# Patch embedding, disentangled attention, routed second attention and feed-forward network

A Trainium2 kernel in raw Bass, and a series of changes to it. Each change is traced through the code, then its result is given.

The kernel embeds 64 images of 36 tokens, applies a first attention layer with relative position terms, a routed second attention and a feed-forward layer, each engine having its own instruction stream and counting semaphores ordering them. The first attention walks 32 image pairs: in trip `n` the tensor engine runs `scores(n)` into banks 0 to 2 or 3 to 5, `turn(n - 3)` into bank 6 and `blend(n - 4)` into bank 7. For each pair the vector engine adds the position term into one of the `NR` = 4 slots of `sring` and takes the row maximum, GpSimd subtracts it, the scalar engine takes the exponential, the vector engine forms the reciprocal sum and GpSimd multiplies by it. The scalar engine also drains bank 6 with `pt_copy` and bank 7 with `o_copy`. `keep_clock` issues products into columns 0:256 of bank 6 whose values nobody uses; they keep the tensor engine busy while it would otherwise wait.

## The inputs

The reference program's inputs, by name, type and shape:

~~~text
x: float32 [64, 3, 96, 96]
L0_tok_ln_gamma: float32 [3840]
L0_tok_ln_beta: float32 [3840]
L0_tok_W: float32 [192, 3840]
L0_tok_b: float32 [192]
L0_attn_Wq: float32 [192, 192]
L0_attn_bq: float32 [192]
L0_attn_Wk: float32 [192, 192]
L0_attn_bk: float32 [192]
L0_attn_Wv: float32 [192, 192]
L0_attn_bv: float32 [192]
L0_attn_rel_table: float32 [255, 192]
L0_attn_Wpk: float32 [192, 192]
L0_attn_bpk: float32 [192]
L0_attn_Wpq: float32 [192, 192]
L0_attn_bpq: float32 [192]
L0_attn_Wo: float32 [192, 192]
L0_attn_bo: float32 [192]
L0_ffn_g1: float32 [192]
L0_ffn_b1: float32 [192]
L0_ffn_g2: float32 [192]
L0_ffn_b2: float32 [192]
L0_ffn_Wr: float32 [192]
L0_ffn_br: float32 []
L0_ffn_Wq: float32 [192, 192]
L0_ffn_bq: float32 [192]
L0_ffn_Wk: float32 [192, 192]
L0_ffn_bk: float32 [192]
L0_ffn_Wv: float32 [192, 192]
L0_ffn_bv: float32 [192]
L0_ffn_Wo: float32 [192, 192]
L0_ffn_bo: float32 [192]
L0_ffn_Wm: float32 [192, 192]
L0_ffn_bm: float32 [192]
L0_ffn_W1: float32 [192, 768]
L0_ffn_bf1: float32 [768]
L0_ffn_W2: float32 [768, 192]
L0_ffn_bf2: float32 [192]
~~~

## The kernel

This version passes the check below. Parts that the changes do not touch are left out, as marked.

~~~python
from contextlib import ExitStack
import concourse.bass as bass
from concourse import mybir
F32 = mybir.dt.float32
ALU = mybir.AluOpType
ACT = mybir.ActivationFunctionType
AX = mybir.AxisListType
P = 128
B = 64
GRID = 6
T = GRID * GRID
D = 192
HALF = D // 2
H = 12
DH = D // H
FF = 4 * D
CH = 3
PATCH = 16
PDIM = PATCH * PATCH * 5 * CH
EPS = 1e-5
NT = B * T // P
TPR = NT // GRID
TOK = B * T
CHUNK = TPR * P
REL = 2 * T - 1
WIN = T + 1
NB = 12
NQ = NB // 2 + 1
ROW = CH * NQ * B
QW = NQ * B
GQ = 3
NR = 4
H3 = 3
GW = H3 * DH
OROWS = 64 + GW
HT_COLS = H * T
PAIRS = B // 2
NSEL = 5
SLOT = NSEL + 1
BIAS_ROWS = ["tok_b", "bv1", "bo1", "b1", "bm", "bo2", "bf2"]
COLS = ["bq1", "bk1", "bpk", "bpq", "bq2", "bk2", "g1", "b1", "g2", "b2", "bv2"]
WCH = 24
NMIX = 9
WRAW = WCH + 6
def build(nc, x, wtok, gam, bet, watt, wout, relt, wffn, w2, brow, col, bf1, br, cst, lower, out):
    with ExitStack() as ctx:
        def sb(name, shape):
            return ctx.enter_context(nc.sbuf_tensor(name, shape, F32))
        def sem(name):
            return ctx.enter_context(nc.semaphore(name))
# ... lines 51 to 59 left out
        bias = sb("bias", [P, len(BIAS_ROWS), D])
        cs = sb("cs", [P, 2 * P + 6 + 2 + 2 + 1 + T])
        colb = sb("colb", [HALF, 2 * len(COLS)])
        bf1s = sb("bf1s", [P, FF // P])
        brs = sb("brs", [P, 1])
        st = sb("st", [P, 128])
        ident = cs[:, 0:P]
        ident2 = cs[:, P:2 * P]
        hmask = cs[0:HALF, 2 * P:2 * P + 6]
        emask = cs[0:HALF, 2 * P + 6:2 * P + 8]
        sidem = cs[:, 2 * P + 8:2 * P + 10]
        imgc = cs[:, 2 * P + 10:2 * P + 11]
        rowc = cs[:, 2 * P + 11:2 * P + 11 + T]
        def brow_bc(name):
            return bias[:, BIAS_ROWS.index(name), :]
        def fcol(name, m):
            k = 2 * COLS.index(name) + m
            return colb[:, k:k + 1]
# ... lines 78 to 103 left out
        cring = ann[:, 0:4 * HT_COLS].rearrange("p (s n c) -> p s n c", s=2, n=2)
        sring = ann[:, 4 * HT_COLS:8 * HT_COLS].rearrange("p (s c) -> p s c", s=NR)
        ptr = arg[:, 0:800].rearrange("p (s k c) -> p s k c", s=2, k=4)
        vbd = arg[:, 1200:1200 + 8 * D].rearrange("p (s n o) -> p s n o", s=2, n=4)
        ot = aht[:, :].rearrange("p (m t b) -> p m t b", m=2, t=T)
        relts = arg[0:HALF, 0:4 * REL].rearrange("p (v m r) -> p v m r", v=2, m=2)
        pks = arg[0:HALF, 4 * REL:8 * REL].rearrange("p (v m r) -> p v m r", v=2, m=2)
        mx = st[:, 64:64 + NR * H].rearrange("p (s h) -> p s h", s=NR)
        rs = sb("rs", [P, NR, H])
        stats = sb("stats", [P, TPR, 6])
        mv = sb("mv", [P, TPR, 2])
# ... lines 115 to 120 left out
        FFC = 5 * D + 1 + FF
# ... lines 122 to 170 left out
        idx = ctx.enter_context(nc.sbuf_tensor("idx", [P, 4], mybir.dt.uint32))
# ... lines 172 to 175 left out
        bank = ctx.enter_context(nc.psum_tensor("bank", [P, 8, 512], F32))
        vd = nc.dram_tensor("v_scratch", [TOK, D], F32, kind="Internal").ap()
        v2d = nc.dram_tensor("v2_scratch", [TOK, D], F32, kind="Internal").ap()
        nd = nc.dram_tensor("normed_scratch", [TOK, D], F32, kind="Internal").ap()
        sd = nc.dram_tensor("chosen_scratch", [TOK, D], F32, kind="Internal").ap()
        cd = nc.dram_tensor("c_scratch", [B, T, HT_COLS], F32, kind="Internal").ap()
# ... lines 182 to 227 left out
        ring_zero = sem("ring_zero")
        pad_zero = sem("pad_rows_zero")
        sbank_zero = sem("sbank_zero")
        c_in = [sem("c_in0"), sem("c_in1")]
# ... lines 232 to 238 left out
        s_inv = sem("probs_inv")
        s_nrm = sem("probs_ready")
        pt_ps = sem("probsT_ps")
        pt_sb = sem("probsT_ready")
# ... lines 243 to 315 left out
        XCH = [(0, 1), (1, 3), (3, 5), (5, 7), (7, 9), (9, 11), (11, 12)]
        xv = xs
        def window(i):
            return [(a, 2 * i - 1 + a) for a in range(4) if 0 <= 2 * i - 1 + a < NB]
        def load_x(eng, k):
            r0, r1 = XCH[k]
            for h in range(2):
                eng.dma_start(xs[64 * h:64 * h + 64, r0:r1, :, 1 - h:NQ - h, :],
                              x[64 * h:64 * h + 64, r0:r1, :, :, :]).then_inc(s_x[k], 16)
        @block.sync
        def _(sp):
            sp.dma_start(gams[:, :], gam).then_inc(s_gb, 16)
            sp.dma_start(bets[:, :], bet).then_inc(s_gb, 16)
            def load_w(k):
                sp.dma_start(wraw[:, 6 * k:6 * k + 6, :], wtok[:, 6 * k:6 * k + 6, :]).then_inc(s_w[k], 16)
# ... lines 331 to 353 left out
            def load_c(g):
                if g >= 2:
                    sp.wait_ge(s_sum, 2 * g - 2)
                for ib in range(2):
                    sp.dma_start(cring[64 * ib:64 * ib + T, g % 2, :, :],
                                 cd[4 * g + ib:4 * g + ib + 3:2, :, :].rearrange("n i c -> i n c")
                                 ).then_inc(c_in[g % 2], 16)
            def load_v(g):
                if g >= 2:
                    sp.wait_ge(o_ps, 2 * g - 2)
                if g == 0:
                    sp.wait_ge(pad_zero, 1)
                for r in range(H3):
                    sp.dma_start(vbd[T * r:T * r + T, g % 2, :, :].rearrange("p n (k c) -> p (n k) c", c=GW)[:, :, r * DH:(r + 1) * DH],
                                 vd.rearrange("(t b) (k c) -> t (b k) c", b=B, c=GW)[:, 16 * g:16 * g + 16, r * DH:(r + 1) * DH]
                                 ).then_inc(v_in[g % 2], 16)
# ... lines 370 to 393 left out
            def load_chosen(i):
                if i >= 4:
                    sp.wait_ge(h2_ready, TPR * (i - 3))
                sp.dma_start(scr[:, TPR * (i % 4):TPR * (i % 4) + TPR, :],
                             sd[i * CHUNK:(i + 1) * CHUNK, :].rearrange("(n p) o -> p n o", p=P)).then_inc(sc_in[i % 4], 16)
# ... lines 399 to 408 left out
        def _(pe):
            def tok_product(n, a, r, first, last):
                k = 0
                for s in range(2):
                    for c in range(CH):
                        q0 = 2 * (n % TPR) + s
                        pe.matmul(bank[:, n % (2 * TPR), 0:D + 1], xs[:, r, c, q0:q0 + 2, :], wg[:, a, s, c, :],
                                  start=(first and k == 0), stop=(last and k == 2 * CH - 1))
                        k += 1
            def tok_squares(i):
                pe.wait_ge(ss_ready, i + 1)
                for n in range(TPR * i, TPR * i + TPR):
                    pe.matmul(bank[:, n % (2 * TPR), D + 8:D + 9], ssum[:, i % 2, n % TPR * P:n % TPR * P + P], ones[:, 0:1],
                              start=True, stop=True).then_inc(tok_ps, 1)
            def tok_row(i):
                rows = window(i)
# ... lines 425 to 433 left out
                else:
                    pe.wait_ge(wg_ready, 8)
                    for n in range(TPR * i, TPR * i + TPR):
# ... lines 437 to 440 left out
                        if n == TPR + 1:
                            pe.wait_ge(red_ready, 2)
                            for k in range(2):
                                mm = pe.matmul(bank[:, 6, k * D:(k + 1) * D], ones[:, :], red[:, k, :], start=True, stop=True)
                            mm.then_inc(swcb_ps, 1)
                tok_squares(i)
            def h_turn(n):
                pe.wait_ge(h_ready, n + 1)
                if n >= 2:
                    pe.wait_ge(ht_ready, n - 1)
                for m in range(2):
                    mm = pe.transpose(bank[0:HALF, 6 + n % 2, m * P:(m + 1) * P],
                                      nat[:, n, m * HALF:(m + 1) * HALF], ident)
                mm.then_inc(htr_ps, 1)
            pe.wait_ge(ones_set, 1)
# ... lines 456 to 464 left out
                        h_turn(n)
            for jj in range(TPR):
                h_turn(TPR * (GRID - 1) + jj)
            pe.wait_ge(s_wat, 32)
            pe.wait_ge(s_rel, 16)
            pe.wait_ge(h_ready, NT)
            for v in range(2):
                for m in range(2):
                    for kk in range(2):
                        mm = pe.matmul(bank[0:HALF, 0, (2 * v + m) * REL:(2 * v + m + 1) * REL],
                                       wat[:, 3 + v, kk, m * HALF:(m + 1) * HALF], relts[:, v, kk, :],
                                       start=(kk == 0), stop=(kk == 1))
            mm.then_inc(pk_ps, 1)
            pe.wait_ge(pk_sb, 1)
            for i in range(GRID):
                pe.wait_ge(ht_ready, TPR * (i + 1))
                for which in range(2):
                    for m in range(2):
                        u = 4 * i + 2 * which + m
                        if u >= 6:
                            o = u - 6
                            if o % 4 < 2:
                                pe.wait_ge(q_ready, 2 * (o // 4) + o % 4 + 1)
                            else:
                                pe.wait_ge(k_ready, 2 * (2 * (o // 4) + o % 4 - 2) + 2)
                        for kk in range(2):
                            mm = pe.matmul(bank[0:HALF, u % 6, 0:CHUNK], wat[:, which, kk, m * HALF:(m + 1) * HALF],
                                           ht[:, kk, i * CHUNK:(i + 1) * CHUNK], start=(kk == 0), stop=(kk == 1))
                        mm.then_inc(qk_ps, 1)
            pe.wait_ge(q_ready, 2 * GRID)
            pe.wait_ge(k_ready, 4 * GRID)
            pe.wait_ge(bd_ready, 4)
            for jp in range(T // 2):
                if jp >= 4:
                    pe.wait_ge(p2c_act, jp - 3)
                    pe.wait_ge(p2c_dve, jp - 3)
                dst = bank[:, jp % 4, 0:H * WIN].rearrange("p (g m e w) -> p g m e w", g=GQ, m=2, e=2)
                for m in range(2):
                    for e in range(2):
                        mm = pe.matmul(dst[:, :, m, e, :],
                                       ke[:, m, e, 2 * jp:2 * jp + 2, :].rearrange("p t b -> p (t b)"),
                                       bdt[:, 1, m, e:6:2, T - 2 - 2 * jp:T - 2 - 2 * jp + WIN],
                                       start=True, stop=True)
                mm.then_inc(p2c_ps, 1)
            for ip in range(T // 2):
                u = ip + T // 2
                if ip < 4:
                    pe.wait_ge(p2c_act, u - 3)
                    pe.wait_ge(p2c_dve, u - 3)
                else:
                    pe.wait_ge(c_ready, 2 * (ip - 3))
                dst = bank[:, u % 4, 0:H * WIN].rearrange("p (g m e w) -> p g m e w", g=GQ, m=2, e=2)
                for m in range(2):
                    mm = pe.matmul(dst[:, :, m, :, :],
                                   qt[:, m, 2 * ip:2 * ip + 2, :].rearrange("p t b -> p (t b)"),
                                   bdt[:, 0, m, :, T - 2 - 2 * ip:T - 2 - 2 * ip + WIN].rearrange("p (g e) w -> p g e w", e=2),
                                   start=True, stop=True)
                mm.then_inc(c2p_ps, 1)
            for n in range(NT):
                if n >= 2:
                    pe.wait_ge(vz_ready, n - 1)
                for kk in range(2):
                    mm = pe.matmul(bank[:, 6 + n % 2, 0:D], ht[:, kk, n * P:(n + 1) * P], wat[:, 2, kk, :],
                                   start=(kk == 0), stop=(kk == 1))
                mm.then_inc(v_ps, 1)
            def scores(n):
                if n >= 2:
                    pe.wait_ge(s_sum, n - 1)
                for m in range(2):
                    for ib in range(2):
                        for g in range(GQ):
                            mm = pe.matmul(bank[64 * ib:64 * ib + T, GQ * (n % 2) + g, m * 2 * T:(m + 1) * 2 * T],
                                           qt[32 * g:32 * g + 32, m, :, 2 * n + ib],
                                           ke[32 * g:32 * g + 32, m, :, :, 2 * n + ib], start=True, stop=True)
                mm.then_inc(s_ps, 1)
            def keep_clock(products):
                for _ in range(products):
                    pe.matmul(bank[:, 6, 0:2 * P], ident, cs[:, 0:2 * P], start=True, stop=True)
            def turn(n):
                if n:
                    pe.wait_ge(pt_sb, n)
                keep_clock(1)
                pe.wait_ge(s_nrm, n + 1)
                for k in range(4):
                    mm = pe.transpose(bank[0:H3 * T, 6, k * P:(k + 1) * P],
                                      sring[:, n % NR, k * H3 * T:(k + 1) * H3 * T], ident)
                mm.then_inc(pt_ps, 1)
            def blend(n):
                pe.wait_ge(pt_sb, n + 1)
                pe.wait_ge(v_in[n // 2 % 2], 48 * (n // 4 + 1))
                if n:
                    pe.wait_ge(o_sb, n)
                for ib in range(2):
                    for k in range(4):
                        r0, m = 64 * (k % 2), k // 2
                        mm = pe.matmul(bank[r0:r0 + GW, 7, (2 * m + ib) * T:(2 * m + ib + 1) * T],
                                       vbd[:, n // 2 % 2, 2 * (n % 2) + ib, k * GW:(k + 1) * GW],
                                       ptr[:, n % 2, k, 64 * ib:64 * ib + T], start=True, stop=True)
                mm.then_inc(o_ps, 1)
            pe.wait_ge(vz_ready, NT)
            keep_clock(8)
            pe.wait_ge(sbank_zero, 2)
            pe.wait_ge(c_ready, T)
            for n in range(PAIRS + 4):
                if n < PAIRS:
                    scores(n)
                if n < 3:
                    keep_clock((4, 5, 5)[n])
                if n == 3:
                    pe.wait_ge(pad_zero, 2)
                if 0 <= n - 3 < PAIRS:
                    turn(n - 3)
                if n >= 4:
                    blend(n - 4)
            def wo(i):
                for n in range(TPR * i, TPR * i + TPR):
                    if n >= 2:
                        pe.wait_ge(r_ready, n - 1)
                    for m in range(2):
                        mm = pe.matmul(bank[:, n % 2, 0:D], ot[:, m, 2 * n:2 * n + 2, :].rearrange("p t b -> p (t b)"),
                                       wos[:, m, :], start=(m == 0), stop=(m == 1))
                    mm.then_inc(wo_ps, 1)
            def n_turn(i):
                if i >= 2:
                    pe.wait_ge(nt_ready, 2 * (i - 1))
                for n in range(TPR * i, TPR * i + TPR):
                    pe.wait_ge(n_ready, n + 1)
                    for m in range(2):
                        mm = pe.transpose(bank[0:HALF, 4 + 2 * (i % 2) + m, n % TPR * P:n % TPR * P + P],
                                          norm[:, n, m * HALF:(m + 1) * HALF], ident)
                mm.then_inc(n_ps, 1)
            def v2_row(i):
                pe.wait_ge(nt_ready, 2 * (i + 1))
                for n in range(TPR * i, TPR * i + TPR):
                    if n >= 2:
                        pe.wait_ge(v2_ready, n - 1)
                    for kk in range(2):
                        mm = pe.matmul(bank[:, 2 + n % 2, 0:D + 1], nt_[:, kk, n * P:(n + 1) * P], wf[:, kk, WV:WV + D + 1],
                                       start=(kk == 0), stop=(kk == 1))
                    mm.then_inc(v2_ps, 1)
            pe.wait_ge(o_sb, PAIRS)
            for i in range(GRID + 3):
                if i < GRID:
                    wo(i)
                if 2 <= i < GRID + 2:
                    n_turn(i - 2)
                if i >= 3:
                    if i == 3:
                        pe.wait_ge(s_wf, 32)
                    v2_row(i - 3)
            for i in range(GRID):
                if i == 1:
                    pe.wait_ge(zz_ready, 1)
                    pe.matmul(bank[:, 6, 0:T], ident2, zz[:, :, :].rearrange("p e n -> p (e n)"),
                              start=True, stop=True).then_inc(z_ps, 1)
                for m in range(2):
                    u = 2 * i + m
                    if u >= 2:
                        pe.wait_ge(k2_ready, u - 1)
                    else:
                        pe.wait_ge(r_ready, NT)
                    for kk in range(2):
                        mm = pe.matmul(bank[0:HALF, u % 2, 0:CHUNK], wf[:, kk, WK + m * HALF:WK + (m + 1) * HALF],
                                       nt_[:, kk, i * CHUNK:(i + 1) * CHUNK], start=(kk == 0), stop=(kk == 1))
                    mm.then_inc(k2_ps, 1)
            def mix(n):
                if n == NMIX:
                    pe.wait_ge(pm_ready, 1)
                    pe.wait_ge(as_ready, 3)
                if n >= 2:
                    pe.wait_ge(x2_ready, n - 1)
                else:
                    pe.wait_ge(v2_ready, NT)
                for kk in range(2):
                    mm = pe.matmul(bank[:, 2 + n % 2, 0:D], nt_[:, kk, n * P:(n + 1) * P], wf[:, kk, WM:WM + D],
                                   start=(kk == 0), stop=(kk == 1))
                mm.then_inc(x2_ps, 1)
            for n in range(NMIX):
                mix(n)
            pe.wait_ge(oh_ready, 2)
            for m in range(2):
                pe.matmul(bank[0:HALF, 4 + m, SLOT * B:(SLOT + 1) * B], brow_bc("b1")[:, m * HALF:(m + 1) * HALF], wdiag,
                          start=True, stop=True)
            for m in range(2):
                for n in range(NT):
                    mm = pe.matmul(bank[0:HALF, 4 + m, NSEL * B:SLOT * B], norm[:, n, m * HALF:(m + 1) * HALF], pwd[:, n, :],
                                   start=(n == 0), stop=(n == NT - 1))
            pe.wait_ge(g_in, 48)
            for k in range(3):
                rows = P if k < 2 else B
                for m in range(2):
                    mm = pe.transpose(bank[0:HALF, 4 + m, k * P:k * P + rows], gsb[0:rows, k, m * HALF:(m + 1) * HALF],
                                      ident[0:rows, 0:rows])
            mm.then_inc(gt_ps, 1)
            pe.wait_ge(z_exp, 1)
# ... lines 660 to 673 left out
            for n in range(PAIRS):
                for ib in range(2):
                    for m in range(2):
                        q0 = 32 * (2 * ib + m)
                        mm = pe.matmul(bank[q0:q0 + 32, n // 12, n % 12 * T:n % 12 * T + T], qe[:, m, 2 * n + ib, :],
                                       kt[:, m, :, 2 * n + ib], start=True, stop=True)
                if n % 12 == 11 or n == PAIRS - 1:
                    mm.then_inc(l2_ps, 1)
            def turn2(k):
                pe.wait_ge(l2_ready, 2 * (k // 3 + 1))
                if k >= 2:
                    pe.wait_ge(t2_ready, k - 1)
                for n in range(4):
                    mm = pe.transpose(bank[0:W2X, 4 + k % 2, n * P:(n + 1) * P], s2x[:, 4 * k + n, :], ident)
                mm.then_inc(t2_ps, 1)
            def context(k):
                pe.wait_ge(t2_ready, k + 1)
                if k >= 2:
                    pe.wait_ge(c2_ready, 2 * (k - 1))
                for n in range(4):
                    for m in range(2):
                        c0 = (8 * m + 2 * n) * 32
                        mm = pe.matmul(bank[0:HALF, 6 + k % 2, c0:c0 + 64].rearrange("p (e c) -> p e c", e=2),
                                       vj[:, 4 * k + n, m * HALF:(m + 1) * HALF],
                                       pt2[:, k % 2, n, :].rearrange("p (e m c) -> p e m c", e=2, m=2)[:, :, m, :],
                                       start=True, stop=True)
                mm.then_inc(c2_ps, 1)
            pe.wait_ge(vj_in, 32)
# ... lines 702 to 717 left out
            def n2_turn(i):
                if i:
                    pe.wait_ge(n2t_ready, 2 * i)
                for n in range(TPR * i, TPR * i + TPR):
                    pe.wait_ge(n2_ready, n + 1)
                    for m in range(2):
                        mm = pe.transpose(bank[0:HALF, 2 + m, n % TPR * P:n % TPR * P + P],
                                          mrg[:, 2 + i % 2, n % TPR, m * HALF:(m + 1) * HALF], ident)
                mm.then_inc(n2_ps, 1)
            def ffn1(i):
                pe.wait_ge(n2t_ready, 2 * (i + 1))
                for k in range(FF // P):
                    u = 6 * i + k
                    if u >= 2:
                        pe.wait_ge(f1_ready, u - 1)
                    for kk in range(2):
                        mm = pe.matmul(bank[:, 4 + u % 2, 0:CHUNK], wf[:, kk, W1 + k * P:W1 + (k + 1) * P],
                                       nt_[:, kk, i * CHUNK:(i + 1) * CHUNK], start=(kk == 0), stop=(kk == 1))
                    mm.then_inc(f1_ps, 1)
            def ffn2(n):
                i, j = n // TPR, n % TPR
                pe.wait_ge(f1_ready, 6 * (i + 1))
                if n >= 2:
                    pe.wait_ge(y_ready, n - 1)
                for k in range(FF // P):
                    mm = pe.matmul(bank[:, 6 + n % 2, 0:D], hid[:, i % 3, k, j * P:(j + 1) * P], w2s[:, k, :],
                                   start=(k == 0), stop=(k == FF // P - 1))
                mm.then_inc(f2_ps, 1)
# ... lines 746 to 754 left out
        def _(dve):
# ... lines 756 to 761 left out
            def gained(k):
                dve.wait_ge(s_w[k], 16)
                scale = gams[:, 6 * k:6 * k + 6].unsqueeze(2).to_broadcast([P, 6, D])
                dst = wgf[:, 6 * k:6 * k + 6, 0:D] if k < 4 else wgc.rearrange("p a c o -> p (a c) o")
                return dve.tensor_tensor(dst, wraw[:, 6 * k:6 * k + 6, :], scale, ALU.mult)
            def centre_in(a):
                s0, s1 = wg[64:128, 1 + a, 0, :, 0:D], wg[0:64, 1 + a, 1, :, 0:D]
                dve.tensor_tensor(s0, s0, wgc[64:128, a, :, :], ALU.add).then_inc(wg_ready, 1)
                dve.tensor_tensor(s1, s1, wgc[0:64, a, :, :], ALU.add).then_inc(wg_ready, 1)
# ... lines 771 to 779 left out
            def channel_sum(r):
                dve.wait_ge(sq_ready, r + 1)
                dve.tensor_reduce(rsq[:, r % 6, :], sq[:, r % 2, :, :].rearrange("p c q -> p q c"), AX.X,
                                  ALU.add).then_inc(rsq_ready, 1)
            def window_squares(i):
                dve.wait_ge(eu_ready, i + 1)
                if i >= 2:
                    dve.wait_ge(tok_ps, TPR * (i - 1))
                dve.scalar_tensor_tensor(side1, esum[i % 2], sidem[:, 1:2], usum[i % 2], ALU.mult, ALU.add).then_inc(ss_part, 1)
                dve.scalar_tensor_tensor(esum[i % 2], esum[i % 2], sidem[:, 0:1], usum[i % 2], ALU.mult,
                                         ALU.add).then_inc(ss_part, 1)
                dve.wait_ge(ss_part, 2 * i + 2)
                dve.tensor_tensor(ssum[:, i % 2, :], side1[:, 0:CHUNK], esum[i % 2][:, B:B + CHUNK], ALU.add).then_inc(ss_ready, 1)
# ... lines 793 to 851 left out
            dve.wait_ge(bd_ready, 4)
            dve.memset(arg[:, :], 0.0).then_inc(pad_zero, 1)
            dve.wait_ge(tok_ps, NT)
            dve.memset(ann[:, :], 0.0).then_inc(ring_zero, 1)
# ... lines 856 to 863 left out
            def win(u, par, flip):
                w = bank[64 * par:64 * par + 64, u % 4, 0:H * WIN].rearrange("p (h w) -> p h w", w=WIN)
                return w[:, :, 1 - par:1 - par + T]
# ... lines 867 to 885 left out
            for k in range(3):
                dve.wait_ge(vz_out[k], 32)
            dve.memset(sring[96:128, :, :], 0.0).then_inc(pad_zero, 1)
            dve.wait_ge(pad_zero, 2)
            def v3(t):
                return t.rearrange("p (h j) -> p h j", j=T)
            def total(n):
                dve.wait_ge(s_exp, n + 1)
                dve.tensor_reduce(rs[0:100, n % NR, :], v3(sring[0:100, n % NR, :]), AX.X, ALU.add).then_inc(s_tot, 1)
                dve.wait_ge(s_tot, n + 1)
                dve.reciprocal(rs[0:100, n % NR, :], rs[0:100, n % NR, :]).then_inc(s_inv, 1)
            for n in range(PAIRS):
                dve.wait_ge(s_ps, n + 1)
                dve.wait_ge(c_in[n // 2 % 2], 32 * (n // 4 + 1))
                if n >= NR:
                    dve.wait_ge(pt_ps, n - NR + 1)
                def by_group(t):
                    return t.rearrange("p g (m c) -> p g m c", m=2)
                dve.tensor_tensor(sring[0:100, n % NR, :].rearrange("p (m g c) -> p g m c", m=2, g=GQ),
                                  by_group(bank[0:100, GQ * (n % 2):GQ * (n % 2) + GQ, 0:4 * T]),
                                  by_group(cring[0:100, n // 2 % 2, n % 2, :].rearrange("p (g c) -> p g c", g=GQ)),
                                  ALU.add).then_inc(s_sum, 1)
                dve.wait_ge(s_sum, n + 1)
                dve.tensor_reduce(mx[0:100, n % NR, :], v3(sring[0:100, n % NR, :]), AX.X, ALU.max).then_inc(s_max, 1)
                if n:
                    total(n - 1)
            total(PAIRS - 1)
            steps = [0]
            def step(ins):
                steps[0] += 1
                ins.then_inc(dve_step, 1)
            def settle():
                dve.wait_ge(dve_step, steps[0])
            def moments(k, i, src):
                for j in range(TPR):
                    step(dve.bn_stats(stats[:, j, :], src[:, TPR * i + j, :]))
                settle()
                for j in range(TPR):
                    step(dve.bn_aggr(lnb[:, k, TPR * i + j, 0:2], stats[:, j, :]))
                settle()
            def lnv(k, i, c):
                return lnb[:, k, TPR * i:TPR * i + TPR, c]
            def centre(k, dst, src, n, c=2):
                return dve.tensor_scalar(dst, src, lnb[:, k, n, 0:1], lnb[:, k, n, c:c + 1], ALU.subtract, ALU.mult)
            def resid(i):
                for n in range(TPR * i, TPR * i + TPR):
                    dve.wait_ge(wo_ps, n + 1)
                    dve.wait_ge(hb_ready, n + 1)
                    dve.tensor_tensor(nat[:, n, :], bank[:, n % 2, 0:D], nat[:, n, :], ALU.add).then_inc(r_ready, 1)
                dve.wait_ge(r_ready, TPR * (i + 1))
                moments(0, i, nat)
                dve.tensor_scalar(lnv(0, i, 2), lnv(0, i, 1), EPS, None, ALU.add).then_inc(ln_var, 1)
                dve.tensor_scalar(lnv(0, i, 3), lnv(0, i, 1), 1.0 + EPS, EPS * EPS, ALU.mult, ALU.add).then_inc(ln_var, 1)
            def n_norm(i):
                dve.wait_ge(ln_rstd, i + 1)
                for n in range(TPR * i, TPR * i + TPR):
                    centre(0, norm[:, n, :], nat[:, n, :], n, 3).then_inc(n_ready, 1)
                dve.scalar_tensor_tensor(nb1[:, TPR * i:TPR * i + TPR], lnv(0, i, 0), -1.0, lnv(0, i, 2), ALU.mult,
                                         ALU.mult).then_inc(nb_ready, 1)
# ... lines 945 to 1072 left out
            def n2_norm(i):
                dve.wait_ge(ln2_rstd, i + 1)
                if i >= 2:
                    dve.wait_ge(n2_ps, i - 1)
                for n in range(TPR * i, TPR * i + TPR):
                    centre(1, mrg[:, 2 + i % 2, n % TPR, :], norm[:, n, :], n).then_inc(n2_ready, 1)
            def final(i):
                for n in range(TPR * i, TPR * i + TPR):
                    dve.wait_ge(f2_ps, n + 1)
                    dve.wait_ge(res_ready, n + 1)
                    dve.tensor_tensor(nat[:, n, :], bank[:, 6 + n % 2, 0:D], nat[:, n, :], ALU.add).then_inc(y_ready, 1)
                dve.wait_ge(y_ready, TPR * (i + 1))
                moments(2, i, nat)
                dve.tensor_scalar(lnv(2, i, 2), lnv(2, i, 1), EPS, None, ALU.add).then_inc(ln3_var, 1)
            def out_norm(i):
                dve.wait_ge(ln3_rstd, i + 1)
                for n in range(TPR * i, TPR * i + TPR):
                    centre(2, nat[:, n, :], nat[:, n, :], n).then_inc(y_out, 1)
            for i in range(GRID + 2):
                if i < GRID:
                    merged(i)
                    n2_norm(i)
                if i >= 2:
                    final(i - 2)
                    out_norm(i - 2)
        @block.scalar
        def _(act):
            for k in range(2):
                load_x(act, k)
            act.dma_start(cs[:, :], cst).then_inc(s_cst, 16)
            act.wait_ge(pads_left, 1)
            act.wait_ge(pads_right, 1)
            def squares(r):
                act.wait_ge(s_x[(r + 1) // 2], 32)
                if r >= 2:
                    act.wait_ge(rsq_ready, r - 1)
                act.activation(sq[:, r % 2, :, :].rearrange("p c q -> p (c q)"),
                               xs[:, r, :, :, :].rearrange("p c q b -> p (c q b)"), ACT.Square).then_inc(sq_ready, 1)
            for r in range(3):
                squares(r)
            for i in range(GRID + 1):
                for r in (2 * i + 3, 2 * i + 4):
                    if r < NB:
                        squares(r)
                if i:
                    for n in range(TPR * (i - 1), TPR * i):
                        act.wait_ge(htr_ps, n + 1)
                        act.copy(ht[:, :, n * P:(n + 1) * P],
                                 bank[0:HALF, 6 + n % 2, 0:2 * P].rearrange("p (m c) -> p m c", m=2)).then_inc(ht_ready, 1)
            for i in range(GRID):
                for m in range(2):
                    act.wait_ge(qk_ps, 4 * i + 1 + m)
                    act.activation(qt[:, m, GRID * i:GRID * i + GRID, :],
                                   bank[0:HALF, (4 * i + m) % 6, 0:CHUNK].rearrange("p (t b) -> p t b", b=B),
                                   ACT.Identity, bias=colb[:, m:m + 1]).then_inc(q_ready, 1)
            for jp in range(T // 2):
                act.wait_ge(p2c_ps, jp + 1)
                w = bank[0:64, jp % 4, 0:H * WIN].rearrange("p (h w) -> p h w", w=WIN)
                act.copy(cmat[:, :, :, 2 * jp].rearrange("p i h -> p h i"), w[:, :, 1:1 + T]).then_inc(p2c_act, 1)
            for i in range(GRID):
                act.wait_ge(vz_ready, TPR * (i + 1))
                act.dma_start(vd[i * CHUNK:(i + 1) * CHUNK, :].rearrange("(n p) o -> p n o", p=P),
                              vn[:, TPR * (i % 3):TPR * (i % 3) + TPR, :]).then_inc(vz_out[i % 3], 16)
            def pt_copy(n):
                act.wait_ge(pt_ps, n + 1)
                if n >= 2:
                    act.wait_ge(o_ps, n - 1)
                act.copy(ptr[0:H3 * T, n % 2, :, :], bank[0:H3 * T, 6, :].rearrange("p (k c) -> p k c", k=4)[:, :, 0:100]).then_inc(pt_sb, 1)
            def o_copy(n):
                act.wait_ge(o_ps, n + 1)
                act.copy(ot[:, :, :, 2 * n:2 * n + 2].rearrange("p m t b -> p m b t"),
                         bank[0:OROWS, 7, 0:4 * T].rearrange("p (m b t) -> p m b t", m=2, b=2)).then_inc(o_sb, 1)
            act.wait_ge(v_ps, NT)
            act.wait_ge(pad_zero, 1)
            for n in range(PAIRS + 4):
                if n < PAIRS:
                    act.wait_ge(s_sub, n + 1)
                    act.activation(sring[0:100, n % NR, :], sring[0:100, n % NR, :], ACT.Exp,
                                   scale=float((3 * DH) ** -0.5)).then_inc(s_exp, 1)
                if 0 <= n - 3 < PAIRS:
                    pt_copy(n - 3)
                if n >= 4:
                    o_copy(n - 4)
            def router_exp():
                act.wait_ge(z_ps, 1)
                act.wait_ge(nbr_ready, 1)
                act.activation(rt[:, :], bank[:, 6, 0:T], ACT.Exp, scale=-1.0, bias=nbr[:, :]).then_inc(z_exp, 1)
            def turned(i, ps_ready, sb_ready, b, gain, shift):
                act.wait_ge(ps_ready, i + 1)
                for m in range(2):
                    act.activation(nt_[:, m, i * CHUNK:(i + 1) * CHUNK], bank[0:HALF, b + m, 0:CHUNK], ACT.Identity,
                                   scale=fcol(gain, m), bias=fcol(shift, m)).then_inc(sb_ready, 1)
            for i in range(GRID):
                turned(i, n_ps, nt_ready, 4 + 2 * (i % 2), "g1", "b1")
                act.wait_ge(nb_ready, i + 1)
                for n in range(TPR * i, TPR * i + TPR):
                    act.activation(nat[:, n, :], nat[:, n, :], ACT.Identity, scale=lnb[:, 0, n, 2:3],
                                   bias=nb1[:, n:n + 1]).then_inc(h1_ready, 1)
                for n in range(TPR * i, TPR * i + TPR):
                    act.wait_ge(v2_ps, n + 1)
                    act.copy(v2s[:, n, :], bank[:, 2 + n % 2, 0:D + 1]).then_inc(v2_ready, 1)
            for u in range(2 * GRID):
                i, m = u // 2, u % 2
                act.wait_ge(k2_ps, u + 1)
                act.activation(ktf[:, m, i * CHUNK:(i + 1) * CHUNK], bank[0:HALF, u % 2, 0:CHUNK], ACT.Identity,
                               bias=fcol("bk2", m)).then_inc(k2_ready, 1)
                if u == 3:
                    router_exp()
            def mix_out(n):
                act.wait_ge(x2_ps, n + 1)
                act.copy(mixed[:, n, :], bank[:, 2 + n % 2, 0:D]).then_inc(x2_ready, 1)
            for n in range(NMIX):
                mix_out(n)
            for m in range(2):
                act.wait_ge(q2_ps, m + 1)
                act.activation(qs[:, m, :, :].rearrange("p s b -> p (s b)"), bank[0:HALF, 6 + m, 0:NSEL * B], ACT.Identity,
                               bias=fcol("bq2", m)).then_inc(q2_sb, 1)
            for k in range(3):
                n0, n1 = 12 * k, min(12 * k + 12, PAIRS)
                act.wait_ge(l2_cent, k + 1)
                act.activation(s2[:, n0:n1, :], s2[:, n0:n1, :], ACT.Exp, scale=float(DH ** -0.5)).then_inc(l2_exp, 1)
            for k in range(PAIRS // 4):
                act.wait_ge(t2_ps, k + 1)
                if k >= 2:
                    act.wait_ge(c2_ps, k - 1)
                act.copy(pt2[:, k % 2, :, :].rearrange("p n c -> p (n c)"), bank[0:W2X, 4 + k % 2, :]).then_inc(t2_ready, 1)
            for n in range(NMIX, NT):
                mix_out(n)
            for i in range(GRID):
                turned(i, n2_ps, n2t_ready, 2, "g2", "b2")
                for k in range(FF // P):
                    u = 6 * i + k
                    act.wait_ge(f1_ps, u + 1)
                    act.activation(hid[:, i % 3, k, :], bank[:, 4 + u % 2, 0:CHUNK], ACT.Gelu,
                                   bias=bf1s[:, k:k + 1]).then_inc(f1_ready, 1)
        @block.gpsimd
        def _(pool):
            def rstd_tok(i):
                pool.wait_ge(tvar, i + 1)
                pool.tensor_tensor(rst[:, :], st[:, 3 * TPR:4 * TPR], nhalf[:, 0:TPR], ALU.pow).then_inc(trstd, 1)
            pool.memset(ones[:, :], 1.0).then_inc(ones_set, 1)
            pool.memset(nhalf[:, :], -0.5).then_inc(nhalf_set, 1)
            pool.wait_ge(ones_set, 1)
            pool.wait_ge(nhalf_set, 1)
            pool.memset(xs[64:128, :, :, NQ - 1, :].rearrange("p r c b -> p (r c) b"), 0.0).then_inc(pads_right, 1)
            pool.wait_ge(pads_right, 1)
            def beta_w():
                pool.wait_ge(wg_ready, 8)
                pool.wait_ge(wc_ready, 4)
                pool.wait_ge(s_gb, 32)
                pool.tensor_tensor(wraw, wraw, bets[:, :].unsqueeze(2).to_broadcast([P, WRAW, D]), ALU.mult).then_inc(wb_ready, 1)
            for i in range(GRID):
                pool.wait_ge(rsq_ready, min(2 * i + 3, NB))
                if i >= 2:
                    pool.wait_ge(ss_ready, i - 1)
                pool.tensor_tensor(esum[i % 2], rsq[:, 2 * i % 6, :], rsq[:, (2 * i + 1) % 6, :], ALU.add).then_inc(esum_set, 1)
                outer = [r for r in (2 * i - 1, 2 * i + 2) if 0 <= r < NB]
                if len(outer) == 2:
# ... lines 1231 to 1244 left out
            for n in range(PAIRS + 1):
                if n < PAIRS:
                    pool.wait_ge(s_max, n + 1)
                    sv = sring[0:100, n % NR, :].rearrange("p (h j) -> p h j", j=T)
                    pool.tensor_tensor(sv, sv, mx[0:100, n % NR, :].unsqueeze(2).to_broadcast([100, H, T]),
                                       ALU.subtract).then_inc(s_sub, 1)
                if n:
                    k = n - 1
                    pool.wait_ge(s_inv, k + 1)
                    sv = sring[0:100, k % NR, :].rearrange("p (h j) -> p h j", j=T)
                    pool.tensor_tensor(sv, sv, rs[0:100, k % NR, :].unsqueeze(2).to_broadcast([100, H, T]),
                                       ALU.mult).then_inc(s_nrm, 1)
            def rstd(k, i, var_ready, rstd_ready):
                pool.wait_ge(var_ready, i + 1)
                pool.tensor_tensor(lnb[:, k, TPR * i:TPR * i + TPR, 2], lnb[:, k, TPR * i:TPR * i + TPR, 2], nhalf[:, 0:TPR],
                                   ALU.pow).then_inc(rstd_ready, 1)
# ... lines 1261 to 1276 left out
            def shift_mix(n):
                pool.wait_ge(x2_ready, n + 1)
                pool.tensor_tensor(mixed[:, n, :], mixed[:, n, :], brow_bc("bm"), ALU.add).then_inc(mb_ready, 1)
# ... lines 1280 to 1288 left out
            def residual(n):
                pool.wait_ge(h2_ready, n + 1)
                pool.tensor_tensor(nat[:, n, :], nat[:, n, :], norm[:, n, :], ALU.add).then_inc(res_part, 1)
                pool.wait_ge(res_part, n + 1)
                pool.tensor_tensor(nat[:, n, :], nat[:, n, :], brow_bc("bf2"), ALU.add).then_inc(res_ready, 1)
# ... lines 1294 to 1301 left out
def kernel(**a):
# ... lines 1303 to 1321 left out
    def split(w):
        return w.reshape(2, HALF, -1).transpose(1, 0, 2)
    A, F = "L0_attn_", "L0_ffn_"
# ... lines 1325 to 1362 left out
    for name, v in arrays.items():
        feed[f"in_{name}"] = np.ascontiguousarray(v)
        args.append(nc.dram_tensor(f"in_{name}", feed[f"in_{name}"].shape, F32, kind="ExternalInput").ap())
    args.append(nc.dram_tensor("out_0", (B, T, D), F32, kind="ExternalOutput").ap())
# ... lines 1367 to 1370 left out
~~~

## The check

Each version is built for the chip and then run in the instruction-level simulator with its race detector on. The run must end, and the outputs must be finite and agree with the reference within bounds. A version can fail by a data race (a PSUM bank conflict among them), a semaphore race, a deadlock, NaN or inf, wrong values, a read of memory that it has not written, or a refusal by the build. The simulator fills memory that was never written with NaN and refuses most reads of bytes that still belong to an earlier tile.

## Change 1, to the kernel above

~~~diff
--- before.py
+++ after.py
@@ -543,7 +543,7 @@
             def turn(n):
                 if n:
                     pe.wait_ge(pt_sb, n)
-                keep_clock(1)
+                keep_clock(0)
                 pe.wait_ge(s_nrm, n + 1)
                 for k in range(4):
                     mm = pe.transpose(bank[0:H3 * T, 6, k * P:(k + 1) * P],
~~~

The call in `turn` goes from `keep_clock(1)` to `keep_clock(0)`, so no filler product is issued into `bank` 6 between the `pt_sb` wait and the `s_nrm` wait. Two things are to be checked: whether the transposes alone write every element of `bank` 6 that `pt_copy` reads, and whether the waits on `pt_sb` and `s_nrm` still order those transposes after their producers and readers.

`turn(n)` runs four transposes, `k` = 0 to 3, into `bank[0:H3 * T, 6, k * P:(k + 1) * P]`: partitions 0:108 and all 512 columns. `pt_copy(n)` reads partitions 0:108 and columns 0:100 of each 128-column block. A filler wrote columns 0:256 only, so blocks 2 and 3 never held one. Each element that the copy reads comes from a transpose, and the Trainium skill's page "PSUM — Partial Sum Buffer" says that four transposes packed into one bank accumulate nothing, so the bank needs no earlier product.

With 0, `for _ in range(products)` makes no trip, and a filler carries no `then_inc`, so every semaphore count stays as it was. `pt_sb` at `n` says that `pt_copy(n - 1)` has finished reading; `s_nrm` at `n + 1` says that the multiply of pair `n` has landed in `sring` slot `n % NR`. From `n` = 1 on both waits stand ahead of the first transpose; for `n` = 0 no copy precedes, and `pe.wait_ge(vz_ready, NT)` covers the readers of the value products. The last transpose raises `pt_ps` to `n + 1`, for which `pt_copy(n)` waits, and matmuls complete in program order, so all four are there.

Verdict: it passes the check.

Result: the version passed the check.

## Change 2, to the kernel above

~~~diff
--- before.py
+++ after.py
@@ -537,14 +537,10 @@
                                            qt[32 * g:32 * g + 32, m, :, 2 * n + ib],
                                            ke[32 * g:32 * g + 32, m, :, :, 2 * n + ib], start=True, stop=True)
                 mm.then_inc(s_ps, 1)
-            def keep_clock(products):
-                for _ in range(products):
-                    pe.matmul(bank[:, 6, 0:2 * P], ident, cs[:, 0:2 * P], start=True, stop=True)
             def turn(n):
+                pe.wait_ge(s_nrm, n + 1)
                 if n:
                     pe.wait_ge(pt_sb, n)
-                keep_clock(1)
-                pe.wait_ge(s_nrm, n + 1)
                 for k in range(4):
                     mm = pe.transpose(bank[0:H3 * T, 6, k * P:(k + 1) * P],
                                       sring[:, n % NR, k * H3 * T:(k + 1) * H3 * T], ident)
@@ -561,6 +557,9 @@
                                        vbd[:, n // 2 % 2, 2 * (n % 2) + ib, k * GW:(k + 1) * GW],
                                        ptr[:, n % 2, k, 64 * ib:64 * ib + T], start=True, stop=True)
                 mm.then_inc(o_ps, 1)
+            def keep_clock(products):
+                for _ in range(products):
+                    pe.matmul(bank[:, 6, 0:2 * P], ident, cs[:, 0:2 * P], start=True, stop=True)
             pe.wait_ge(vz_ready, NT)
             keep_clock(8)
             pe.wait_ge(sbank_zero, 2)
@@ -569,7 +568,7 @@
                 if n < PAIRS:
                     scores(n)
                 if n < 3:
-                    keep_clock((4, 5, 5)[n])
+                    keep_clock((2, 5, 5)[n])
                 if n == 3:
                     pe.wait_ge(pad_zero, 2)
                 if 0 <= n - 3 < PAIRS:
~~~

`turn` loses its filler product and waits on `s_nrm` before `pt_sb`, `keep_clock` is defined after `blend`, and the first early filler count drops from 4 to 2. Two things are to be checked: whether the swapped waits in `turn` can both be met without a cycle through `pt_copy`, and whether every remaining `keep_clock` write to `bank` 6 precedes the first `turn` and follows earlier readers.

Take `turn(m)`, issued in tensor trip `m + 3`. `s_nrm` at `m + 1` needs the multiply of pair `m`, hence the exponential of pair `m` in scalar trip `m`; the copies ahead of it end with `pt_copy(m - 4)` and `o_copy(m - 5)`, which need `turn(m - 4)` and `blend(m - 5)`. `pt_sb` at `m` needs `pt_copy(m - 1)` in scalar trip `m + 2`, behind the exponential of pair `m + 2`, which goes back to `scores(m + 2)`. All of this tensor work is issued before `turn(m)`, and no instruction stands between the two waits, so their order closes no circle.

The remaining fillers are `keep_clock(8)` and 2, 5 and 5 products at `n` = 0, 1 and 2; `turn(0)` comes at `n` = 3. The 18 value products used banks 6 and 7, and `pe.wait_ge(vz_ready, NT)` holds the first filler until all 18 are released. The next reader, `pt_copy(0)`, waits for the last transpose of `turn(0)`. By the Trainium skill's page "TensorE: Matmul & The Clock Gate" matmuls complete in program order, so every filler has landed by then.

Verdict: it passes the check.

Result: the version passed the check.

## Change 3, to the kernel above

~~~diff
--- before.py
+++ after.py
@@ -537,14 +537,10 @@
                                            qt[32 * g:32 * g + 32, m, :, 2 * n + ib],
                                            ke[32 * g:32 * g + 32, m, :, :, 2 * n + ib], start=True, stop=True)
                 mm.then_inc(s_ps, 1)
-            def keep_clock(products):
-                for _ in range(products):
-                    pe.matmul(bank[:, 6, 0:2 * P], ident, cs[:, 0:2 * P], start=True, stop=True)
             def turn(n):
+                pe.wait_ge(s_nrm, n + 1)
                 if n:
                     pe.wait_ge(pt_sb, n)
-                keep_clock(1)
-                pe.wait_ge(s_nrm, n + 1)
                 for k in range(4):
                     mm = pe.transpose(bank[0:H3 * T, 6, k * P:(k + 1) * P],
                                       sring[:, n % NR, k * H3 * T:(k + 1) * H3 * T], ident)
@@ -561,6 +557,9 @@
                                        vbd[:, n // 2 % 2, 2 * (n % 2) + ib, k * GW:(k + 1) * GW],
                                        ptr[:, n % 2, k, 64 * ib:64 * ib + T], start=True, stop=True)
                 mm.then_inc(o_ps, 1)
+            def keep_clock(products):
+                for _ in range(products):
+                    pe.matmul(bank[:, 6, 0:2 * P], ident, cs[:, 0:2 * P], start=True, stop=True)
             pe.wait_ge(vz_ready, NT)
             keep_clock(8)
             pe.wait_ge(sbank_zero, 2)
@@ -570,6 +569,8 @@
                     scores(n)
                 if n < 3:
                     keep_clock((4, 5, 5)[n])
+                elif n < PAIRS:
+                    keep_clock(1)
                 if n == 3:
                     pe.wait_ge(pad_zero, 2)
                 if 0 <= n - 3 < PAIRS:
~~~

The filler product leaves `turn`, whose `s_nrm` wait now precedes its `pt_sb` wait, and one filler product per pair is issued in the loop after `scores(n)` from n = 3 on. Two things are to be checked: whether the waits in `turn` can be met in their new order, and whether `pt_copy` has finished with `bank` 6 before each loop `keep_clock` product writes it.

In `turn(m)`, `s_nrm` at `m + 1` rests on the multiply and the exponential of pair `m`, in scalar trip `m`. `pt_sb` at `m` rests on `pt_copy(m - 1)` in scalar trip `m + 2`, behind an exponential that goes back to `scores(m + 2)`. Tensor trip `m + 3` holds `turn(m)`, so everything needed was issued before it, and no instruction separates the two waits. They can be met in either order.

The filler at `n` = 3 precedes `turn(0)`, and no copy of turned probabilities exists yet. At `n` = 4 the order is `scores(4)`, one filler, then `turn(1)`. The only wait ahead of that filler in this trip is `s_sum` at 3, raised by the vector engine's sum of pair 2, which involves no `pt_copy`. `pt_sb` at 1 is awaited inside `turn(1)`, after the filler. `pt_copy(0)` starts once `pt_ps` is 1, that is after `turn(0)`, and reads partitions 0:108 of `bank` 6, while the filler writes partitions 0:128, columns 0:256. Tensor write and scalar read share the bank and its quadrants with no order, and columns 0:100 and 128:228 can be overwritten before they are copied.

Verdict: it fails with a data race.

Result: the version failed with a data race.

~~~text
PsumBankConflict: PSUM bank conflict (core 0): Activation READ(bank) and the earlier PE WRITE(bank) both use PSUM bank 6, partitions 0-31, and nothing orders them: the earlier instruction is PE instruction #740 and engine Activation is only synchronized with PE instructions through #727. Two engines may not access one 2048-byte PSUM bank within the same 32-partition quadrant at the same time, reads included and whether or not their bytes overlap (here partitions 0-127 on PE and 0-107 on Activation): the bank is one single-ported RAM per partition and the hardware does not arbitrate. On trn2 the NEFF runs to completion and NRT reports TRAINIUM_NC_ERROR_TYPE_PSUM_COLLISION (NRT_EXEC_COMPLETED_WITH_ERR, code 1004), a colliding read can return corrupted data and a colliding Activation or DVE write is mostly dropped; measured for every pairing of a PE write, an Activation read or write and a DVE read or write in one block, clean across quadrants and across banks. Order the two with a semaphore wait, or put them on different banks. (neuron-cc's scheduler fences such pairs, in a pass concourse does not run; Tile serializes the accesses to each PSUM bank.)
[cut]
~~~

## Change 4, on top of change 2

~~~diff
--- before.py
+++ after.py
@@ -537,10 +537,14 @@
                                            qt[32 * g:32 * g + 32, m, :, 2 * n + ib],
                                            ke[32 * g:32 * g + 32, m, :, :, 2 * n + ib], start=True, stop=True)
                 mm.then_inc(s_ps, 1)
+            def keep_clock(products):
+                for _ in range(products):
+                    pe.matmul(bank[:, 6, 0:2 * P], ident, cs[:, 0:2 * P], start=True, stop=True)
             def turn(n):
-                pe.wait_ge(s_nrm, n + 1)
                 if n:
                     pe.wait_ge(pt_sb, n)
+                keep_clock(3)
+                pe.wait_ge(s_nrm, n + 1)
                 for k in range(4):
                     mm = pe.transpose(bank[0:H3 * T, 6, k * P:(k + 1) * P],
                                       sring[:, n % NR, k * H3 * T:(k + 1) * H3 * T], ident)
@@ -568,7 +572,9 @@
                 if n < PAIRS:
                     scores(n)
                 if n < 3:
-                    keep_clock((2, 5, 5)[n])
+                    keep_clock((4, 8, 8)[n])
+                elif n < PAIRS:
+                    keep_clock(3)
                 if n == 3:
                     pe.wait_ge(pad_zero, 2)
                 if 0 <= n - 3 < PAIRS:
~~~

`keep_clock` is also defined before `turn`, which gets three filler products between its `pt_sb` and `s_nrm` waits; the early counts become 4, 8, 8, and three more follow `scores(n)` from n = 3 on. Two things are to be checked: whether the fillers after `scores(n)` are ordered behind the previous `pt_copy` of `bank` 6, and whether those inside `turn` are ordered behind it too.

At `n` = 3 the three fillers after `scores(3)` come before `turn(0)`. At `n` = 4 three more follow `scores(4)`, whose wait is `s_sum` at 3: the sum of pair 2, which depends on `scores(2)` and on no copy. By then `turn(0)` has put its transposes into `bank` 6 and raised `pt_ps` to 1, and `pt_copy(0)` waits for just that count. The wait that would cover the copy, `pt_sb` at 1, opens `turn(1)`, after the three fillers. The fillers write partitions 0:128, columns 0:256; the copy reads partitions 0:108 across all four blocks. Neither side waits for the other.

Inside `turn(n)` the three fillers follow `pe.wait_ge(pt_sb, n)`, so for `n` of 1 and above `pt_copy(n - 1)` has finished; for `n` = 0 there is no earlier copy. Those are ordered. The two definitions of `keep_clock` have the same body, so the later binding alters nothing.

The loop's own fillers break the version: in the trip of `n` = 4 the tensor engine writes `bank` 6 while the scalar engine may be reading it, and probabilities not yet copied are replaced.

Verdict: it fails with a data race.

Result: the version failed with a data race.

~~~text
PsumBankConflict: PSUM bank conflict (core 0): Activation READ(bank) and the earlier PE WRITE(bank) both use PSUM bank 6, partitions 0-31, and nothing orders them: the earlier instruction is PE instruction #752 and engine Activation is only synchronized with PE instructions through #738. Two engines may not access one 2048-byte PSUM bank within the same 32-partition quadrant at the same time, reads included and whether or not their bytes overlap (here partitions 0-127 on PE and 0-107 on Activation): the bank is one single-ported RAM per partition and the hardware does not arbitrate. On trn2 the NEFF runs to completion and NRT reports TRAINIUM_NC_ERROR_TYPE_PSUM_COLLISION (NRT_EXEC_COMPLETED_WITH_ERR, code 1004), a colliding read can return corrupted data and a colliding Activation or DVE write is mostly dropped; measured for every pairing of a PE write, an Activation read or write and a DVE read or write in one block, clean across quadrants and across banks. Order the two with a semaphore wait, or put them on different banks. (neuron-cc's scheduler fences such pairs, in a pass concourse does not run; Tile serializes the accesses to each PSUM bank.)
[cut]
~~~

## Change 5, on top of change 2

~~~diff
--- before.py
+++ after.py
@@ -543,7 +543,7 @@
                     pe.wait_ge(pt_sb, n)
                 for k in range(4):
                     mm = pe.transpose(bank[0:H3 * T, 6, k * P:(k + 1) * P],
-                                      sring[:, n % NR, k * H3 * T:(k + 1) * H3 * T], ident)
+                                      sring[:, n % 3, k * H3 * T:(k + 1) * H3 * T], ident)
                 mm.then_inc(pt_ps, 1)
             def blend(n):
                 pe.wait_ge(pt_sb, n + 1)
@@ -561,20 +561,21 @@
                 for _ in range(products):
                     pe.matmul(bank[:, 6, 0:2 * P], ident, cs[:, 0:2 * P], start=True, stop=True)
             pe.wait_ge(vz_ready, NT)
-            keep_clock(8)
+            keep_clock(14)
             pe.wait_ge(sbank_zero, 2)
+            pe.wait_ge(pad_zero, 2)
             pe.wait_ge(c_ready, T)
-            for n in range(PAIRS + 4):
+            for n in range(PAIRS + 3):
                 if n < PAIRS:
                     scores(n)
-                if n < 3:
-                    keep_clock((2, 5, 5)[n])
-                if n == 3:
-                    pe.wait_ge(pad_zero, 2)
-                if 0 <= n - 3 < PAIRS:
-                    turn(n - 3)
-                if n >= 4:
-                    blend(n - 4)
+                if n == 0:
+                    keep_clock(2)
+                if n == 1:
+                    keep_clock(14)
+                if 0 <= n - 2 < PAIRS:
+                    turn(n - 2)
+                if n >= 3:
+                    blend(n - 3)
             def wo(i):
                 for n in range(TPR * i, TPR * i + TPR):
                     if n >= 2:
~~~

The tensor engine runs `turn` two pairs and `blend` three pairs behind `scores`, `turn` indexes `sring` by `n % 3`, the `pad_zero` wait moves ahead of the loop, and filler counts change. Two things are to be checked: whether `turn` reads the `sring` slot that the other engines fill for the same pair, and whether the shorter lag stays free of a wait cycle with `pt_copy`.

The vector, scalar and GpSimd engines keep pair `n` in `sring` slot `n % NR`, with `NR` = 4; `turn` now reads slot `n % 3`. Pairs 0 to 2 agree. Pair 3 lives in slot 3, but `turn(3)` reads slot 0, which pair 4 takes over under a wait for `pt_ps` at 1, that is for `turn(0)`. GpSimd's multiply of pair 4 rewrites slot 0 in place and raises `s_nrm` to 5, while `turn(3)` waits for `s_nrm` at 4 and `pt_sb` at 3. The latter means `pt_copy(2)`, behind the exponential of pair 5 and so behind the subtraction of pair 5; in GpSimd's trip 5 the multiply of pair 4 comes after that subtraction. Nothing orders it against the transposes of `turn(3)`.

For the lag, `turn(n - 2)` needs `pt_copy(n - 3)`, behind the exponential of pair `n`; that rests on `scores(n)`, issued earlier in the same tensor trip, and the copy needs `turn(n - 3)`. No circle forms.

Slot 0 also holds the wrong pair, a second fault that appears only when outputs are compared; the unordered read of `sring` is met first, at the access itself.

Verdict: it fails with a data race.

Result: the version failed with a data race.

~~~text
RaceCondition: Single-core race (core 0)
READ(arena_nn) without proper synchronization with prior op WRITE(arena_nn) which is Pool instruction #60, but this READ is only synchronized with Pool instructions through #59.
Prior Instruction I-5084 :  PL TensorTensor wait:S[probs_inv]>=5 out=[dt.float32@arena_nn_set+1728:[[3456, 100], [1, 432]]] in=[dt.float32@arena_nn_set+1728:[[3456, 100], [1, 432]], dt.float32@rs_set:[[48, 100], [1, 12], [0, 36]]] op=AluOpType.mult  update:S[probs_ready]++1
Current Instruction I-1284 :  PE Matmult wait:S[probsT_ready]>=3 out=[dt.float32@bank_set+3072:[[4096, 108], [1, 128]]] in=[dt.float32@cs_set:[[303, 128], [1, 128]], dt.float32@arena_nn_set+1728:[[3456, 128], [1, 108]]] start_tensor_calc=True stop_tensor_calc=True is_transpose=True tile_size=(128, 128) tile_position=(0, 0) 
~~~

## Change 6, to the kernel above

~~~diff
--- before.py
+++ after.py
@@ -543,7 +543,6 @@
             def turn(n):
                 if n:
                     pe.wait_ge(pt_sb, n)
-                keep_clock(1)
                 pe.wait_ge(s_nrm, n + 1)
                 for k in range(4):
                     mm = pe.transpose(bank[0:H3 * T, 6, k * P:(k + 1) * P],
@@ -561,6 +560,9 @@
                                        vbd[:, n // 2 % 2, 2 * (n % 2) + ib, k * GW:(k + 1) * GW],
                                        ptr[:, n % 2, k, 64 * ib:64 * ib + T], start=True, stop=True)
                 mm.then_inc(o_ps, 1)
+            def keep_clock(products):
+                for _ in range(products):
+                    pe.matmul(bank[:, 6, 0:2 * P], ident, cs[:, 0:2 * P], start=True, stop=True)
             pe.wait_ge(vz_ready, NT)
             keep_clock(8)
             pe.wait_ge(sbank_zero, 2)
@@ -1145,14 +1147,14 @@
             act.wait_ge(v_ps, NT)
             act.wait_ge(pad_zero, 1)
             for n in range(PAIRS + 4):
+                if 0 <= n - 3 < PAIRS:
+                    pt_copy(n - 3)
+                if n >= 4:
+                    o_copy(n - 4)
                 if n < PAIRS:
                     act.wait_ge(s_sub, n + 1)
                     act.activation(sring[0:100, n % NR, :], sring[0:100, n % NR, :], ACT.Exp,
                                    scale=float((3 * DH) ** -0.5)).then_inc(s_exp, 1)
-                if 0 <= n - 3 < PAIRS:
-                    pt_copy(n - 3)
-                if n >= 4:
-                    o_copy(n - 4)
             def router_exp():
                 act.wait_ge(z_ps, 1)
                 act.wait_ge(nbr_ready, 1)
~~~

`turn` loses its filler product, a second identical `keep_clock` is defined after `blend`, and the scalar engine runs `pt_copy(n - 3)` and `o_copy(n - 4)` before the exponential of pair n. Two things are to be checked: whether the copies placed first wait only on work that needs no later exponential, and whether the transposes in `turn` fill all of `bank` 6 that `pt_copy` reads.

In scalar trip `n`, `pt_copy(n - 3)` waits for `pt_ps` at `n - 2`, from `turn(n - 3)`. That needs `s_nrm` at `n - 2`, hence the reciprocal of pair `n - 3` and the exponential of pair `n - 3`, three scalar trips back. It also needs `pt_sb` at `n - 3`, from `pt_copy(n - 4)` one trip back. `scores(n)`, ahead of it on the tensor engine, needs the sum of pair `n - 2`, which waits for `scores(n - 2)` and `turn(n - 6)` and follows the reciprocal of pair `n - 4`; the copy's own wait on `o_ps` looks back to `blend(n - 5)`. `o_copy(n - 4)` needs `blend(n - 4)`, which waits for `pt_copy(n - 4)` and `o_copy(n - 5)`. None of these needs the exponential of pair `n`, so both copies can go first.

The four transposes write partitions 0:108 and columns 0:128, 128:256, 256:384 and 384:512 of `bank` 6. `pt_copy` reads partitions 0:108, columns 0:100 of each block, so it reads only transposed values. `pt_sb` at `n` still stands ahead of the transposes, `pt_ps` ahead of the copy. The second `keep_clock` has the same body; its remaining calls are all ahead of `turn(0)`.

Verdict: it passes the check.

Result: the version passed the check.

## Change 7, on top of change 6

~~~diff
--- before.py
+++ after.py
@@ -543,6 +543,7 @@
             def turn(n):
                 if n:
                     pe.wait_ge(pt_sb, n)
+                keep_clock(3)
                 pe.wait_ge(s_nrm, n + 1)
                 for k in range(4):
                     mm = pe.transpose(bank[0:H3 * T, 6, k * P:(k + 1) * P],
@@ -571,7 +572,7 @@
                 if n < PAIRS:
                     scores(n)
                 if n < 3:
-                    keep_clock((4, 5, 5)[n])
+                    keep_clock((4, 8, 8)[n])
                 if n == 3:
                     pe.wait_ge(pad_zero, 2)
                 if 0 <= n - 3 < PAIRS:
@@ -1147,14 +1148,14 @@
             act.wait_ge(v_ps, NT)
             act.wait_ge(pad_zero, 1)
             for n in range(PAIRS + 4):
+                if n < PAIRS:
+                    act.wait_ge(s_sub, n + 1)
+                    act.activation(sring[0:100, n % NR, :], sring[0:100, n % NR, :], ACT.Exp,
+                                   scale=float((3 * DH) ** -0.5)).then_inc(s_exp, 1)
                 if 0 <= n - 3 < PAIRS:
                     pt_copy(n - 3)
                 if n >= 4:
                     o_copy(n - 4)
-                if n < PAIRS:
-                    act.wait_ge(s_sub, n + 1)
-                    act.activation(sring[0:100, n % NR, :], sring[0:100, n % NR, :], ACT.Exp,
-                                   scale=float((3 * DH) ** -0.5)).then_inc(s_exp, 1)
             def router_exp():
                 act.wait_ge(z_ps, 1)
                 act.wait_ge(nbr_ready, 1)
~~~

`turn` gains three filler products between its `pt_sb` and `s_nrm` waits, the early counts become 4, 8, 8, and the scalar engine again runs each exponential before `pt_copy` and `o_copy`. Two things are to be checked: whether every filler write to `bank` 6 falls outside the time between a `turn` and its `pt_copy`, and whether the restored scalar order leaves every wait satisfiable.

The early fillers, 8 ahead of the loop and 4, 8 and 8 at `n` = 0, 1 and 2, precede `turn(0)` at `n` = 3. Those in `turn(n)` follow `pt_sb` at `n`, raised when `pt_copy(n - 1)` completes, and precede the transposes of pair `n`. After those transposes the next filler is in `turn(n + 1)`, behind `pt_sb` at `n + 1`, so behind `pt_copy(n)`. Between them the loop issues `blend` into bank 7 and `scores` into banks 0 to 5. No filler falls between a turn and its copy.

In scalar trip `n` the exponential needs the subtraction and maximum of pair `n`, hence `scores(n)` and, for the slot, `pt_ps` at `n - 3` from `turn(n - 4)`. Ahead of `scores(n)` the tensor engine needs `pt_copy(n - 5)` and `o_copy(n - 6)`, both in scalar trip `n - 2`. `pt_copy(n - 3)` then needs `turn(n - 3)`, which waits for `pt_copy(n - 4)`, and `o_copy(n - 4)` needs `blend(n - 4)`, which waits for `o_copy(n - 5)`; both are in scalar trip `n - 1`. Every wait looks back, so all can be met.

Verdict: it passes the check.

Result: the version passed the check.
